# A change to a kernel

A Trainium2 kernel in raw Bass. Each change is traced through the code before it is run; then its result is given, and at the end why.

## The inputs

From the reference program:

~~~python
kernel_name = 'mk_adaln_ffn_d2_seqx_r8_c1b74d'
~~~

The reference program's inputs, by name, type and shape:

~~~text
x: float32 [16, 128, 128]
cond_256: float32 [16, 32]
L0_cond_Wqkv: float32 [384, 128]
L0_cond_bqkv: float32 [384]
L0_cond_Wout: float32 [128, 128]
L0_cond_bout: float32 [128]
L0_cond_Wc1: float32 [128, 160]
L0_cond_bc1: float32 [128]
L0_cond_Wc2: float32 [16, 128]
L0_cond_bc2: float32 [16]
L0_cond_We1: float32 [128, 32]
L0_cond_be1: float32 [128]
L0_cond_We2: float32 [128, 128]
L0_cond_be2: float32 [128]
L0_cond_ln_g: float32 [128]
L0_cond_ln_b: float32 [128]
L0_ffn_w_q: float32 [128, 2048]
L0_ffn_bn_gamma: float32 [2048]
L0_ffn_bn_beta: float32 [2048]
L0_ffn_keys: float32 [8, 32, 2, 128]
L0_ffn_down_embed: float32 [1024, 128]
L0_ffn_up_embed: float32 [1024, 128]
L1_cond_rms_w: float32 [128]
L1_cond_wg_W: float32 [128, 8]
L1_cond_wg_b: float32 [8]
L1_cond_gg_W: float32 [32, 8]
L1_cond_gg_b: float32 [8]
L1_cond_W1: float32 [8, 128, 256]
L1_cond_b1: float32 [8, 256]
L1_cond_W2: float32 [8, 256, 256]
L1_cond_b2: float32 [8, 256]
L1_cond_W3: float32 [8, 256, 128]
L1_cond_b3: float32 [8, 128]
L1_ffn_Wg: float32 [128, 8]
L1_ffn_W1: float32 [8, 128, 512]
L1_ffn_b1: float32 [8, 512]
L1_ffn_W2: float32 [8, 512, 128]
L1_ffn_b2: float32 [8, 128]
~~~

## The kernel

This version passes the check below. Parts that the changes do not touch are left out, as marked.

~~~python
from contextlib import ExitStack
import numpy as np
import concourse.bass as bass
from concourse import mybir
F32 = mybir.dt.float32
U32 = mybir.dt.uint32
ALU = mybir.AluOpType
ACT = mybir.ActivationFunctionType
AX_X = mybir.AxisListType.X
P = 128
B = 16
NH, HD = 16, 8
# ... lines 13 to 15 left out
PH = 8
NK = 32
NE = 8
# ... lines 19 to 22 left out
RING = 8
COLS_A = dict(wqT=128, wkT=128, wvT=128, bq=1, bk=1, head_of=16, woT=128, wo=128, wc1T=128, wc2T=16,
              we2T=128, peT=128, ident=128, bout=1, bc1=1, be1=1, gamma=16, beta=16, keysT=512)
# ... lines 26 to 44 left out
def program(nc, xtok, xT, pA, pL, pC, pR, p8, wq, wqT, down, up, w1, w2, w3, f1, f2, out):
# ... lines 46 to 51 left out
    with ExitStack() as ctx:
        def sb(name, shape, dt=F32):
            return ctx.enter_context(nc.sbuf_tensor(name, shape, dt))
        def sem(name):
            return ctx.enter_context(nc.semaphore(name))
        x_all = sb("x_all", [P, B, P])
        x1T_all = sb("x1T_all", [P, TOK])
        downT = sb("downT", [P, NK * NK])
        up_sb = sb("up_sb", [P, PH, P])
# ... lines 61 to 67 left out
        ident = sb("ident", [P, P])
# ... lines 69 to 76 left out
        region = sb("region", [P, 2 * RING, 1024])
        flat = region[:, :, :].rearrange("p a n -> p (a n)")
        used = [0]
        def part(n):
            used[0] += n
            assert used[0] <= 2 * RING * 1024
# ... lines 83 to 116 left out
        S = [region[:, n, :] for n in range(RING)]
        E = [region[:, RING + n, :] for n in range(RING)]
        x1s = [sb(f"x1s{a}", [P, P]) for a in range(2)]
        sim = [sb(f"sim{a}", [P, 16, NK]) for a in range(2)]
        top_keys = sb("top_keys", [P, 16, 8])
        pairs = sb("pairs", [P, PH, 8, 8])
        top = [sb(f"top{a}", [P, PH, 8]) for a in range(2)]
        neg_max = [sb(f"neg_max{a}", [P, PH]) for a in range(2)]
        dtop = sb("dtop", [P, PH, 8])
# ... lines 126 to 131 stand in the diff
        G = [G_both[:, 1024 * a:1024 * a + 1024] for a in range(2)]
        D = [W_both[:, 512 * r:512 * r + 512] for r in range(FG)]
        ET = [G_both[:, 512 * r:512 * r + 512] for r in range(FG)]
        o_c, T = W_both[:, :], G_both[:, :]
        PT = sb("PT", [P, 1024])
        x2s = [sb(f"x2s{a}", [P, P]) for a in range(2)]
# ... lines 138 to 154 left out
        besti = sb("besti", [P, 2, 8], U32)
        bestf = sb("bestf", [P, 2, 8])
        pick = sb("pick", [P, 2, NE])
        cw = sb("cw", [P, 2, NE])
        cwT = sb("cwT", [NE, 2 * P])
        unused = sb("unused", [P, 1])
# ... lines 161 to 166 stand in the diff
        pe_setup, dve_setup, act_setup, pool_setup = (sem(n + "_setup") for n in ("pe", "dve", "act", "pool"))
        pe_norm, dve_norm, pool_norm, act_norm = (sem(n + "_norm") for n in ("pe", "dve", "pool", "act"))
        s_x = sem("s_x")
        s_qk, s_proj = sem("s_qk"), sem("s_proj")
        s_q, s_kh = sem("s_q"), sem("s_kh")
        s_vst, s_v, s_vs = sem("s_vst"), sem("s_v"), sem("s_vs")
        s_tanh, s_coh, s_tl = sem("s_tanh"), sem("s_coh"), sem("s_tl")
        s_ec, s_cden = sem("s_ec"), sem("s_cden")
        s_S, s_mx, s_D, s_E, s_T, s_ET, s_pv = (sem("att_" + n) for n in ("S", "mx", "D", "E", "T", "ET", "pv"))
# ... lines 176 to 179 left out
        t_top, t_ez, t_zs, t_rz = (sem("t_" + n) for n in ("top", "ez", "zs", "rz"))
        t_Hp, t_G = sem("t_Hp"), sem("t_G")
        t_P, t_Tp, t_PT, t_x2p, t_x2, t_xst, t_ssq, t_trp, t_x2T = (
            sem("t_" + n) for n in ("P", "Tp", "PT", "x2p", "x2", "xst", "ssq", "trp", "x2T"))
        h_S, h_E, h_me, h_w = sem("h_S"), sem("h_E"), sem("h_me"), sem("h_w")
        e_h1, e_r1, e_h2, e_r2, e_hf, e_g = (sem("e_" + n) for n in ("h1", "r1", "h2", "r2", "hf", "g"))
        e_y, e_acc = sem("e_y"), sem("e_acc")
# ... lines 187 to 189 left out
        g_cw, g_cwTp, g_cwT, g_bias, g_badd, g_cTp, g_cT = (
            sem("g_" + n) for n in ("cw", "cwTp", "cwT", "bias", "badd", "cTp", "cT"))
        tables = sem("tables")
        g_out = sem("g_out")
        def wait(eng, s, value):
            if not isinstance(value, int) or value > 0:
                eng.wait_ge(s, value)
        def col(ap, i):
            return ap[:, ds(i, 1)] if not isinstance(i, int) else ap[:, i:i + 1]
        def cols(ap, i, n=P):
            return ap[:, ds(i * n, n)] if not isinstance(i, int) else ap[:, i * n:(i + 1) * n]
        def tile_of(ap, t):
            if isinstance(t, int):
                return ap[:, t, :]
            return ap[:, ds(t, 1), :].rearrange("p a n -> p (a n)")
        block = ctx.enter_context(nc.Block())
        @block.sync
        def _(sp):
# ... lines 208 to 213 left out
            sp.dma_start(ident[:, :], pA[:, A_AT["ident"][0]:A_AT["ident"][1]]).then_inc(ld_l, 16)
# ... lines 215 to 217 left out
            for dst, src in ((downT[:, :], down), (x_all[:, :, :], xtok.rearrange("b s e -> s b e")),
# ... lines 219 to 228 left out
            def store(Gn):
                sp.wait_ge(e_acc, 16 * Gn + 16)
# ... lines 231 to 237 left out
        def _(pool):
# ... lines 239 to 249 left out
            def values(b):
# ... lines 251 to 253 left out
                pool.tensor_tensor(heads(v_aug)[:, :, 0:HD], heads(v_stage), heads(R("bv")), ALU.add).then_inc(s_v, 1)
# ... lines 255 to 260 left out
            def head_keys(b):
                pool.wait_ge(s_q, b + 1)
                for r in range(FG):
                    wait(pool, s_S, FG * (b - 1) + r + 1)
                    pool.tensor_tensor(k_heads[:, 512 * r:512 * r + 512].rearrange("p (g n) -> p g n", g=FG),
                                       kT.unsqueeze(1).broadcast_to([P, FG, P]),
                                       A("head_of", FG * r, FG * r + FG).unsqueeze(2).broadcast_to([P, FG, P]),
                                       ALU.mult).then_inc(s_kh, 1)
            def stage_x1(t, a):
                wait(pool, t_Hp, 2 * t - 2)
                pool.tensor_copy(x1s[a][:, :], cols(x1T_all, t)).then_inc(t_x1s, 1)
# ... lines 272 to 279 left out
            def attend(b, more):
# ... lines 281 to 283 left out
                if more:
# ... lines 285 to 295 left out
            def pair_scores(t, a, h):
                hs = 8 * t + h
                if h == 0:
                    pool.wait_ge(t_simr, t + 1)
                wait(pool, h_me, hs - RING + 1)
                pool.tensor_tensor(
                    S[h].rearrange("p (i j) -> p i j", i=NK),
                    sim[a][:, h, :].unsqueeze(2).broadcast_to([P, NK, NK]),
# ... lines 304 to 311 stand in the diff
                pool.tensor_copy(tile_of(x_all, t), x2s[a][:, :]).then_inc(t_xst, 1)
            for c in range(4):
                pool.wait_ge(dve_norm, NORM_DVE.index(f"vareps{c}") + 1)
                pool.tensor_tensor(rstd[:, 4 * c:4 * c + 4], small[:, 4 * c:4 * c + 4], mhalf[:, 0:4],
                                   ALU.pow).then_inc(pool_norm, 1)
            def turn(g, peer, new, more=True):
                t = 2 * g
                if peer and new:
                    pair_scores(t, 0, 7)
                if new:
                    weigh(t - 1, 1)
                if more:
                    stage_x1(t + 2, 0)
                if new:
# ... lines 326 to 328 left out
                if not peer:
# ... lines 330 to 333 left out
                if more:
# ... lines 335 to 337 left out
                if more:
# ... lines 339 to 348 left out
            turn(NG - 1, True, True, more=False)
            turn(NG, False, True, more=False)
        @block.tensor
        def _(pe):
            def mm(o, l, r, start=True, stop=True):
                return pe.matmul(o, l, r, start=start, stop=stop)
# ... lines 355 to 357 left out
            mm(bank(7, 0, B), C("wc1c"), C("csT")).then_inc(pe_setup, 1)
            mm(bank(6, 0, B), C("we1T"), C("csT")).then_inc(pe_setup, 1)
            pe.wait_ge(dve_setup, DVE_SETUP.index("gate_rhs") + 1)
            mm(bank(5, 0, P), ones[0:CD, :], gate_rhs[0:CD, :]).then_inc(pe_setup, 1)
            pe.wait_ge(act_setup, 1)
            mm(banks[0:B, 1, 0:P], thT[:, 0:B], A("we2T")).then_inc(pe_setup, 1)
            def project(b):
                pe.wait_ge(s_x, b + 1)
                wait(pe, s_q, b)
                mm(bank(0, 0, P), A("wqT"), xTs)
                mm(bank(0, P, 2 * P), A("wkT"), xTs).then_inc(s_qk, 1)
                wait(pe, s_tanh, b)
                mm(bank(7, 0, P), xTs, A("wvT"))
                mm(bank(7, P, 2 * P), A("wc1T"), xTs).then_inc(s_proj, 1)
            def coherence(b):
                pe.wait_ge(s_tanh, b + 1)
                wait(pe, s_tl, b)
                mm(bank(1, 0, NH), thT, A("wc2T")).then_inc(s_coh, 1)
            def scores(b, r):
# ... lines 377 to 379 left out
                mm(bank(2 + r), qT, k_heads[:, 512 * r:512 * r + 512]).then_inc(s_S, 1)
            def transposes(b, r):
                pe.wait_ge(s_E, FG * b + r + 1)
                for g in range(FG):
                    m = pe.transpose(banks[:, 2 + r, P * g:P * g + P], D[r][:, P * g:P * g + P], A("ident"))
                m.then_inc(s_T, 1)
            def values(b, r):
                pe.wait_ge(s_ET, FG * b + r + 1)
                for g in range(FG):
                    h = FG * r + g
                    m = mm(bank(6, 9 * h, 9 * h + 9), ET[r][:, P * g:P * g + P], v_aug[:, 9 * h:9 * h + 9])
                m.then_inc(s_pv, 1)
            def out_T(b):
                pe.wait_ge(s_os, b + 1)
                pe.transpose(bank(6, 144, 272), o_s, A("ident")).then_inc(s_oTp, 1)
            def out_proj(b):
                pe.wait_ge(s_oT, b + 1)
                mm(bank(6, 144, 272), A("woT"), oT).then_inc(s_x1p, 1)
            def out_query(c, to):
                mm(bank(to), A("wo"), wq_sb[:, 512 * c:512 * c + 512]).then_inc(pe_setup, 1)
            def first_inputs(c):
# ... lines 401 to 407 left out
                mm(bank(c), x1s[0][:, :], downT[:, 512 * c:512 * c + 512]).then_inc(t_Hp, 1)
            def attend(b, more, project_more, first=False):
                transposes(b, 0)
                transposes(b, 1)
                if not more:
# ... lines 413 to 425 left out
                if more:
# ... lines 427 to 431 left out
                mm(bank(6, 384, 512), ones, v_aug.rearrange("p (h d) -> p h d", d=9)[:, :, 0:HD]).then_inc(s_vs, 1)
                for r in range(FG):
                    values(b, r)
                    if more and r < FG - 1:
# ... lines 436 to 438 left out
                if more:
# ... lines 440 to 445 left out
            pe.transpose(bank(1, 0, B), field_b[0:B, :], A("ident")[0:B, 0:B]).then_inc(pe_setup, 1)
# ... lines 447 to 449 left out
            mm(banks[0:B, 6, 0:P], fpT, A("peT")).then_inc(pe_setup, 1)
            out_query(1, 3)
            pe.wait_ge(dve_setup, DVE_SETUP.index("fa") + 1)
            pe.transpose(bank(1, 0, B), fa[0:B, :], A("ident")[0:B, 0:B]).then_inc(pe_setup, 1)
# ... lines 454 to 469 left out
            def cov_U(c):
                mm(bank(2 + c), cov, U[:, 512 * c:512 * c + 512]).then_inc(pe_norm, 1)
            def variance(c):
                wait_norm(f"T{c}")
                for k in range(4):
                    m = mm(bank(2 + c, k, k + 1), T[:, P * (4 * c + k):P * (4 * c + k + 1)], ones[:, 0:1])
                m.then_inc(pe_norm, 1)
            def folded_keys(c):
                wait_norm(f"ka{c}")
                for k in range(4 * c, 4 * c + 4):
                    m = mm(bank(2 + c // 2, NK * (k % 8), NK * (k % 8) + NK), wqT_sb[:, P * k:P * k + P],
# ... lines 481 to 484 left out
            mm(bank(7, 0, P), mean_bc, A("ident")).then_inc(pe_norm, 1)
            pe.wait_ge(s_x1, B)
            for t in range(B):
                if t % 4 == 0:
                    wait_norm(f"centred{t // 4}")
                m = mm(bank(6, 0, P), o_c[:, P * t:P * t + P], o_c[:, P * t:P * t + P],
# ... lines 491 to 500 left out
            mm(bank(7), ones, kb, start=True, stop=False)
# ... lines 502 to 506 left out
            wait_norm("weff1")
            mm(bank(7), x1neg, weff[:, :], start=False, stop=True).then_inc(pe_norm, 1)
            def key_scores(t, a):
                pe.wait_ge(t_x1s, t + 1)
                wait(pe, t_simr, t)
# ... lines 512 to 531 stand in the diff
                    m = mm(bank(6, 0, P), PT[:, P * c:P * c + P], up_sb[:, c, :], start=(c == 0), stop=(c == 7))
                m.then_inc(t_x2p, 1)
            def x2_T(t, a):
                pe.wait_ge(t_x2, t + 1)
                pe.transpose(bank(6, P, 2 * P), x2s[a][:, :], ident[:, :]).then_inc(t_trp, 1)
            def gate1(Gn):
                pe.wait_ge(t_x2T, 2 * Gn + 2)
                wait(pe, g_badd, 2 * Gn)
                for a in range(2):
                    m = mm(bank(7, 8 * a, 8 * a + 8), x2T[:, P * a:P * a + P], L("wgr"))
                m.then_inc(g_g1p, 1)
            def gate2(Gn):
                pe.wait_ge(g_cT, Gn + 1)
                for a in range(2):
                    m = mm(bank(7, 8 * a, 8 * a + 8), cT[:, P * a:P * a + P], L("wgf"))
                m.then_inc(g_g2p, 1)
            def weights_cwT(n):
                pe.wait_ge(g_cw, n + 1)
                for a in range(2):
                    m = pe.transpose(banks[0:NE, 7, P * a:P * a + P], cw[:, a, :], ident[:, :])
                m.then_inc(g_cwTp, 1)
            def weighted_bias(n, name):
                lo, hi = E_AT[name]
                pe.wait_ge(g_cwT, n + 1)
                for a in range(2):
                    m = mm(bank(7, 256 + P * a, 384 + P * a), cwT[:, P * a:P * a + P], epack[:, lo:hi])
                m.then_inc(g_bias, 1)
            def hidden1(Gn, e):
# ... lines 560 to 563 left out
                for n in range(2):
                    m = mm(bank(2, 256 * n, 256 * n + 256), w1_sb[:, e, P * n:P * n + P], x2T[:, :])
                m.then_inc(e_h1, 1)
            def hidden2(Gn, e):
                pe.wait_ge(e_r1, 8 * Gn + e + 1)
                wait(pe, e_r2, 8 * Gn + e)
                for n in range(2):
                    for k in range(2):
                        m = mm(bank(3, 256 * n, 256 * n + 256), w2_sb[:, e, k, P * n:P * n + P], H1[e % 2][:, k, :],
# ... lines 573 to 583 stand in the diff
                for b in range(2):
                    if e == 0:
                        pe.wait_ge((e_r1, e_r2)[b], 8 * Gn + 8)
                    else:
                        pe.wait_ge(e_g, 16 * Gn + 2 * e - 1 + b)
                    for f in range(2 * b, 2 * b + 2):
                        m = mm(bank(2 + b, 256 * (f % 2), 256 * (f % 2) + 256), f1_sb[:, e, P * f:P * f + P], cT[:, :])
                    m.then_inc(e_hf, 1)
            def sum_T(Gn):
                pe.wait_ge(e_acc, 16 * Gn + 8)
                for a in range(2):
                    m = pe.transpose(bank(7, P * a, P * a + P), acc[:, a, :], ident[:, :])
# ... lines 596 to 602 left out
            key_scores(0, 0)
            key_scores(1, 1)
            def turn(g, peer, new, old, more=True):
                t, G1, G2 = 2 * g, g - 1, g - 2
                for s in range(16):
                    if s < 4 and old:
# ... lines 609 to 614 stand in the diff
                        weights_cwT(2 * G2 + 1)
# ... lines 616 to 622 stand in the diff
                        key_scores(t + 2, 0)
                    if s == 4 and new:
                        gate1(G1)
                        hidden1(G1, 0)
                    if s == 4 and old:
                        outputs2(G2, 7)
                    if 4 <= s < 12 and new:
                        e = s - 4
                        if e < 7:
# ... lines 632 to 637 stand in the diff
                    if s == 8 and new:
                        weights_cwT(2 * G1)
# ... lines 640 to 647 stand in the diff
                            x2_T(t, 0)
                        if new:
                            outputs1(G1, 7)
                        if peer:
# ... lines 652 to 669 stand in the diff
            with pe.Fori(2, NG - 1) as g:
                turn(g, True, True, True)
            turn(NG - 1, True, True, True, more=False)
            turn(NG, False, True, True, more=False)
            turn(NG + 1, False, False, True, more=False)
        @block.scalar
        def _(act):
            act.wait_ge(pe_setup, 2)
            act.activation(thT[:, 0:B], bank(6, 0, B), ACT.Relu, bias=A("be1")).then_inc(act_setup, 1)
            def projected(b):
# ... lines 680 to 686 left out
                act.activation(v_stage, bank(7, 0, P), ACT.Copy).then_inc(s_vst, 1)
                wait(act, s_coh, b)
                act.activation(thT, bank(7, P, 2 * P), ACT.Tanh, bias=col(hidb, b)).then_inc(s_tanh, 1)
            def exps(b, r):
                act.wait_ge(s_D, FG * b + r + 1)
                act.activation(D[r], D[r], ACT.Exp, scale=float(HD) ** -0.5).then_inc(s_E, 1)
            def probs_T(b, r):
                act.wait_ge(s_T, FG * b + r + 1)
                wait(act, s_pv, FG * (b - 1) + r + 1)
                act.activation(ET[r], bank(2 + r), ACT.Copy).then_inc(s_ET, 1)
            def out_T(b):
                act.wait_ge(s_oTp, b + 1)
                wait(act, s_x1p, b)
                act.activation(oT, bank(6, 144, 272), ACT.Copy, accum_out=col(o_sum, b)).then_inc(s_oT, 1)
# ... lines 701 to 704 left out
            def out_query(c):
                act.wait_ge(pe_setup, PE_SETUP.index(f"U{c}") + 1)
                act.activation(U[:, 512 * c:512 * c + 512], bank((2, 3, 1, 0)[c]), ACT.Copy).then_inc(act_setup, 1)
            def attend(b, more, project_more, first=False):
# ... lines 709 to 721 left out
                act.activation(ec, tl, ACT.Exp, scale=-1.0).then_inc(s_ec, 1)
                if more:
# ... lines 724 to 731 left out
            act.activation(field_a[0:B, :], banks[0:B, 6, 0:P], ACT.Exp, bias=small[0:B, 10:11],
# ... lines 733 to 741 left out
            attend(B - 1, False, False)
            out_T(B - 1)
            out_x1(B - 1)
            def exp_pairs(t, a, h):
                hs = 8 * t + h
# ... lines 747 to 773 stand in the diff
            def squares(t, a):
                act.wait_ge(t_x2, t + 1)
                wait(act, t_ssq, t)
                act.activation(square[:, :], x2s[a][:, :], ACT.Square, accum_out=ssq[:, a:a + 1]).then_inc(t_ssq, 1)
            def x2_T(t, a, Gn):
                act.wait_ge(t_trp, t + 1)
                wait(act, e_h1, 8 * Gn)
                act.activation(x2T[:, P * a:P * a + P], bank(6, P, 2 * P), ACT.Copy).then_inc(t_x2T, 1)
# ... lines 782 to 788 left out
            def sum_T(Gn):
                act.wait_ge(g_cTp, Gn + 1)
                wait(act, e_hf, 16 * Gn)
                act.activation(cT[:, :], bank(7, 0, 256), ACT.Copy).then_inc(g_cT, 1)
# ... lines 793 to 795 left out
            def gate2_exp(Gn):
                act.wait_ge(g_g2p, Gn + 1)
                act.activation(lexp[:, :, :].rearrange("p a e -> p (a e)"), bank(7, 0, 16), ACT.Exp,
                               scale=-1.0).then_inc(g_exp2, 1)
# ... lines 800 to 806 left out
            def hidden_f(Gn, e):
                for b in range(2):
                    act.wait_ge(e_hf, 16 * Gn + 2 * e + b + 1)
                    if b == 0:
                        wait(act, e_y, 16 * Gn + 8 + e - 1)
                    for f in range(2 * b, 2 * b + 2):
                        m = act.activation(HF[e % 2][:, f, :], bank(2 + b, 256 * (f % 2), 256 * (f % 2) + 256),
                                           ACT.Gelu_apprx_tanh, bias=L("bf", 4 * e + f, 4 * e + f + 1))
                    m.then_inc(e_g, 1)
# ... lines 816 to 822 stand in the diff
            exp_top(0)
            for h in range(4):
                exp_pairs(0, 0, h)
            EXPS = {4: [5], 5: [6, 7], 6: [8], 7: [9, 10], 8: [11, 12], 9: [13], 10: [14, 15], 11: [16, 17],
                    12: [18, 19]}
            def turn(g, peer, new, old, more=True):
                t, G1, G2 = 2 * g, g - 1, g - 2
                for s in range(16):
# ... lines 831 to 837 stand in the diff
                    if s == 4 and peer:
                        exp_pairs(t, 0, 4)
                    if s == 4 and new:
                        hidden1(G1, 0)
                    if s == 4 and peer:
                        exp_top(t + 1)
                    if 4 <= s < 11 and new:
# ... lines 845 to 862 stand in the diff
                        squares(t, 0)
                    if s == 12 and new:
# ... lines 865 to 876 stand in the diff
                turn(g, True, True, True)
            turn(NG - 1, True, True, True, more=False)
            turn(NG, False, True, True, more=False)
            turn(NG + 1, False, False, True, more=False)
        @block.vector
        def _(v):
# ... lines 883 to 890 left out
            v.tensor_tensor(gate_rhs[0:CD, :].rearrange("p (b o) -> p b o", b=B), cs, gg, ALU.mult).then_inc(dve_setup, 1)
            v.wait_ge(pe_setup, 1)
            v.tensor_scalar(hidb, bank(7, 0, B), A("bc1"), None, ALU.add).then_inc(dve_setup, 1)
            v.tensor_tensor(gate_rows, R("wgb"), R("ggb"), ALU.add).then_inc(dve_setup, 1)
            setup_done("gate_rows")
            v.wait_ge(pe_setup, PE_SETUP.index("gate_bias") + 1)
            v.tensor_tensor(gate_bias[:, :, :], bank(5, 0, P).rearrange("p (b o) -> p b o", b=B),
                            gate_rows.unsqueeze(1).broadcast_to([P, B, NE]), ALU.add).then_inc(dve_setup, 1)
            v.wait_ge(pe_setup, PE_SETUP.index("field2") + 1)
            v.tensor_tensor(field_a[0:B, :], banks[0:B, 1, 0:P], R("be2", B), ALU.add).then_inc(dve_setup, 1)
# ... lines 901 to 905 left out
            v.tensor_scalar(small[0:B, 8:9], small[0:B, 7:8], 1e-5, None, ALU.add).then_inc(dve_setup, 1)
            v.wait_ge(pool_setup, 5)
            v.tensor_scalar(field_b[0:B, :], field_a[0:B, :], small[0:B, 6:7], small[0:B, 9:10],
                            ALU.subtract, ALU.mult).then_inc(dve_setup, 1)
            setup_done("f3")
            v.tensor_tensor(field_a[0:B, :], field_b[0:B, :], R("ln_g", B), ALU.mult).then_inc(dve_setup, 1)
            setup_done("f4g")
            v.tensor_tensor(field_b[0:B, :], field_a[0:B, :], R("ln_b", B), ALU.add).then_inc(dve_setup, 1)
# ... lines 914 to 916 left out
            v.tensor_reduce(small[0:B, 10:11], banks[0:B, 6, 0:P], AX_X, ALU.max, negate=True).then_inc(dve_setup, 1)
# ... lines 918 to 920 left out
            v.tensor_scalar(fa[0:B, :], field_a[0:B, :], small[0:B, 12:13], FIELD, ALU.mult, ALU.mult).then_inc(dve_setup, 1)
# ... lines 922 to 942 left out
            def attend(b, more):
                v.wait_ge(s_coh, b + 1)
                wait(v, s_ec, b)
                v.tensor_tensor(tl, bank(1, 0, NH), R("bc2"), ALU.add).then_inc(s_tl, 1)
                if more:
                    shifted_scores(b + 1)
                v.wait_ge(s_ec, b + 1)
                v.tensor_scalar(cden, ec, 1e-8 / (1 - FIELD), (1 + 1e-8) / (1 - FIELD), ALU.mult, ALU.add).then_inc(s_cden, 1)
# ... lines 951 to 953 left out
                v.tensor_tensor(zden.unsqueeze(2), o9[:, :, HD:HD + 1], cden.unsqueeze(2), ALU.mult).then_inc(s_zd, 1)
# ... lines 955 to 957 left out
                v.tensor_tensor(o_n.rearrange("p (h d) -> p h d", d=HD), o9[:, :, 0:HD],
                                rz_att.unsqueeze(2).broadcast_to([P, NH, HD]), ALU.mult).then_inc(s_on, 1)
# ... lines 960 to 963 left out
                v.scalar_tensor_tensor(o_s, bank(6, 384, 512), col(fas, b), o_n, ALU.mult, ALU.add).then_inc(s_os, 1)
# ... lines 965 to 974 left out
            v.tensor_reduce(small[:, 16:17], o_sum, AX_X, ALU.add).then_inc(dve_norm, 1)
            norm_done("mean_col")
            v.tensor_scalar(mean_bc, ones, small[:, 16:17], 1.0 / TOK, ALU.mult, ALU.mult).then_inc(dve_norm, 1)
# ... lines 978 to 984 left out
            v.tensor_reduce(small[:, 17:18], x1_sum, AX_X, ALU.add).then_inc(dve_norm, 1)
            norm_done("x1mean")
            v.tensor_scalar(x1neg, ones, small[:, 17:18], -1.0 / TOK, ALU.mult, ALU.mult).then_inc(dve_norm, 1)
            k3 = lambda ap: ap.rearrange("p (c k) -> p c k", k=NK)
            v.tensor_tensor(k3(kb), k3(A("keysT")), A("beta").unsqueeze(2).broadcast_to([P, 16, NK]), ALU.mult).then_inc(dve_norm, 1)
            v.wait_ge(ld_l, 48)
            v.tensor_scalar(L("wgr"), L("wgr"), L("rms"), None, ALU.mult).then_inc(dve_norm, 1)
            v.wait_ge(pe_norm, NORM_PE.index("cov") + 1)
            v.tensor_scalar(cov, bank(6, 0, P), 1.0 / TOK, None, ALU.mult).then_inc(dve_norm, 1)
            def products(c):
                v.wait_ge(pe_norm, NORM_PE.index(f"CU{c}") + 1)
                v.tensor_tensor(T[:, 512 * c:512 * c + 512], bank(2 + c), U[:, 512 * c:512 * c + 512],
                                ALU.mult).then_inc(dve_norm, 1)
            def variance(c):
                v.wait_ge(pe_norm, NORM_PE.index(f"var{c}") + 1)
                v.tensor_scalar(small[:, 4 * c:4 * c + 4], bank(2 + c, 0, 4), 1e-5, None, ALU.add).then_inc(dve_norm, 1)
            def scaled_keys(c):
                v.wait_ge(pool_norm, c + 1)
                v.tensor_tensor(scale_a[:, 4 * c:4 * c + 4], rstd[:, 4 * c:4 * c + 4], A("gamma", 4 * c, 4 * c + 4),
                                ALU.mult).then_inc(dve_norm, 1)
                norm_done(f"scale{c}")
                v.tensor_tensor(k3(ka[:, P * c:P * c + P]), k3(A("keysT", P * c, P * c + P)),
                                scale_a[:, 4 * c:4 * c + 4].unsqueeze(2).broadcast_to([P, 4, NK]), ALU.mult).then_inc(dve_norm, 1)
# ... lines 1008 to 1022 left out
            def key_sums(t, a):
                v.wait_ge(t_simp, t + 1)
                wait(v, h_S, 8 * t - 8)
                v.tensor_tensor(sim[a][:, :, :].rearrange("p c k -> p (c k)"), bank(6), sim_bias[:, :],
                                ALU.add).then_inc(topk, 1)
# ... lines 1028 to 1033 left out
            def pair_sums():
                v.wait_ge(topk, 2)
                v.tensor_tensor(pairs[:, :, :, :],
                                top_keys[:, 0:PH, :].unsqueeze(3).broadcast_to([P, PH, 8, 8]),
                                top_keys[:, PH:16, :].unsqueeze(2).broadcast_to([P, PH, 8, 8]), ALU.add).then_inc(topk, 1)
            def top_pairs(t, a):
                v.wait_ge(topk, 3)
                for h in range(PH):
                    m = v.max(top[a][:, h, :], pairs[:, h, :, :].rearrange("p a b -> p (a b)"))
# ... lines 1043 to 1046 left out
                v.tensor_scalar(neg_max[a][:, :].unsqueeze(2), top[a][:, :, 0:1], -1.0, None, ALU.mult).then_inc(t_sim, 1)
                wait(v, t_ez, t)
                v.tensor_tensor(dtop[:, :, :], top[a][:, :, :], top[a][:, :, 0:1].broadcast_to([P, PH, 8]),
                                ALU.subtract).then_inc(t_top, 1)
            def top_sums(t, a):
                v.wait_ge(t_ez, t + 1)
# ... lines 1053 to 1078 stand in the diff
                v.tensor_scalar(msq[:, :], ssq[:, :], 1.0 / P, 1e-6, ALU.mult, ALU.add).then_inc(g_msq, 1)
            def logits(Gn):
                v.wait_ge(g_rms, Gn + 1)
                v.wait_ge(g_g1p, Gn + 1)
                wait(v, g_exp1, Gn)
                for a in range(2):
                    m = v.scalar_tensor_tensor(lg[:, a, :], bank(7, 8 * a, 8 * a + 8), rms[:, a:a + 1],
                                               tile_of(gate_bias, 2 * Gn + a), ALU.mult, ALU.add)
# ... lines 1087 to 1094 left out
            def exp_sum(Gn):
                v.wait_ge(g_exp1, Gn + 1)
                v.tensor_reduce(lsum[:, :], lexp[:, :, :], AX_X, ALU.add).then_inc(gate, 2)
# ... lines 1098 to 1100 left out
            def probabilities():
                v.wait_ge(gate, 5)
                v.tensor_tensor(prob[:, :, :], lexp[:, :, :], lmax[:, :].unsqueeze(2).broadcast_to([P, 2, NE]),
                                ALU.mult).then_inc(gate, 1)
            def sigmoid_den(Gn):
                v.wait_ge(g_exp2, Gn + 1)
                v.tensor_scalar(lg[:, :, :], lexp[:, :, :], 1.0, None, ALU.add).then_inc(gate, 5)
# ... lines 1108 to 1120 left out
            def index_values():
                v.wait_ge(gate, 8)
                v.tensor_copy(bestf[:, :, :], besti[:, :, :]).then_inc(gate, 1)
            def picks(n):
                v.wait_ge(gate, 9)
                wait(v, g_cwTp, n)
                wait(v, e_acc, 8 * n)
                for a in range(2):
                    v.scalar_tensor_tensor(pick[:, a, :], iota8[:, :], bestf[:, a, 0:1], prob[:, a, :], ALU.is_equal, ALU.mult)
                for a in range(2):
                    m = v.scalar_tensor_tensor(cw[:, a, :], iota8[:, :], bestf[:, a, 1:2], prob[:, a, :], ALU.is_equal, ALU.mult)
                m.then_inc(gate, 1)
            def gate_weights():
                v.wait_ge(gate, 10)
                v.sem_clear(gate)
                v.tensor_tensor(cw[:, :, :], cw[:, :, :], pick[:, :, :], ALU.add).then_inc(g_cw, 1)
            def weights_T(n):
                v.wait_ge(g_cwTp, n + 1)
                wait(v, g_bias, n)
                v.tensor_copy(cwT[:, :], banks[0:NE, 7, 0:2 * P]).then_inc(g_cwT, 1)
            def add_bias(Gn, layer):
                dst = (acc, acc_f)[layer]
                v.wait_ge(g_bias, 2 * Gn + layer + 1)
                v.wait_ge(e_acc, 16 * Gn + 8 * layer + 5)
                v.tensor_tensor(dst[:, :, :], bank(7, 256, 512).rearrange("p (a n) -> p a n", a=2), dst[:, :, :],
                                ALU.add).then_inc(g_badd, 1)
            def add_expert(Gn, n):
                e, layer = n % 8, n // 8
                v.wait_ge(e_y, 16 * Gn + n + 1)
                if n == 0:
                    wait(v, g_cTp, Gn)
                if n == 8:
                    wait(v, g_out, 32 * Gn)
                    v.wait_ge(t_xst, 2 * Gn + 2)
                if e == 0:
                    v.wait_ge(g_cw, 2 * Gn + 1 + layer)
                elif e == 5:
                    v.wait_ge(g_badd, 2 * Gn + 1 + layer)
                else:
# ... lines 1160 to 1166 stand in the diff
                        base = tile_of(x_all, 2 * Gn + a) if n == 8 else dst[:, a, :]
                        m = v.scalar_tensor_tensor(dst[:, a, :], y, weight, base, ALU.mult, ALU.add)
                m.then_inc(e_acc, 1)
            key_sums(0, 0)
            top_keys_of(0, 0)
            pair_sums()
            top_pairs(0, 0)
# ... lines 1174 to 1190 stand in the diff
                        mean_square(G1)
                    if s == 4 and more:
                        key_sums(t + 2, 0)
# ... lines 1194 to 1199 stand in the diff
                        add_peer(t - 1, 1)
                    if s == 11 and peer:
                        add_peer(t, 0)
                    if new:
                        if s == 6:
                            probabilities()
                            two_best()
                        if s == 9:
                            weights_T(2 * G1)
                        if s == 11:
                            add_bias(G1, 0)
# ... lines 1211 to 1227 stand in the diff
                            logit_max()
                            minus_logit_max()
                        if s == 5:
                            exp_sum(G1)
                            exp_recip()
                        if s == 6:
                            two_best_at()
                            index_values()
                            picks(2 * G1)
                            gate_weights()
# ... lines 1238 to 1253 stand in the diff
                        if s == 10:
# ... lines 1255 to 1260 stand in the diff
                            top_sums(t + 1, 1)
            turn(0, True, False, False)
            turn(1, True, True, False)
            with v.Fori(2, NG - 1) as g:
                turn(g, True, True, True)
            turn(NG - 1, True, True, True, more=False)
            turn(NG, False, True, True, more=False)
            turn(NG + 1, False, False, True, more=False)
def kernel(**inputs):
# ... lines 1270 to 1283 left out
    pA = side(dict(
# ... lines 1285 to 1287 left out
        peT=pe.T, ident=_np.eye(P, dtype=f32), bout=c0("bout"), bc1=c0("bc1"), be1=c0("be1"),
# ... lines 1289 to 1314 left out
~~~

## The check

Each version is built for the chip and then run in the instruction-level simulator with its race detector on. The run must end, and the outputs must be finite and agree with the reference within bounds. A version can fail by a data race, a semaphore race, a deadlock, NaN or inf, wrong values, a read of memory that it has not written, or a refusal by the build. The simulator fills memory that was never written with NaN and refuses most reads of bytes that still belong to an earlier tile.

## Change 1, to the kernel above

~~~diff
--- before.py
+++ after.py
@@ -126,6 +126,7 @@
         etop = sb("etop", [P, PH, 8])
         zsum = sb("zsum", [P, PH])
         rz = [sb(f"rz{a}", [P, PH]) for a in range(2)]
+        rz_rel = [sb(f"rz_rel{a}", [P, PH]) for a in range(2)]
         W_both = sb("W_both", [P, 2048])
         G_both = sb("G_both", [P, 2048])
         W = [W_both[:, 1024 * a:1024 * a + 1024] for a in range(2)]
@@ -161,6 +162,7 @@
         banks = ctx.enter_context(nc.psum_tensor("banks", [P, 8, 512], F32))
         def bank(n, a=0, b=512):
             return banks[:, n, a:b]
+        masked = banks[:, 0:2, :].rearrange("p c n -> p (c n)")
         ld_a, ld_c, ld_r, ld_x0, ld_x, ld_wq, ld_wqT = (
             sem("ld_" + n) for n in ("a", "c", "r", "x0", "x", "wq", "wqT"))
         ld_w, ld_l = sem("ld_w"), sem("ld_l")
@@ -304,8 +306,8 @@
                     sim[a][:, PH + h, :].unsqueeze(1).broadcast_to([P, NK, NK]),
                     ALU.add).then_inc(h_S, 1)
             def weigh(t, a):
-                pool.wait_ge(h_w, 8 * t + 8)
-                pool.wait_ge(t_G, t + 1)
+                pool.wait_ge(h_w, 7 * t + 7)
+                pool.wait_ge(t_G, 2 * t + 2)
                 pool.tensor_tensor(W[a], W[a], G[a], ALU.mult).then_inc(t_P, 1)
             def keep_x2(t, a):
                 pool.wait_ge(t_x2, t + 1)
@@ -512,20 +514,20 @@
                 wait(pe, t_x2T, t - 2)
                 mm(bank(6), x1s[a][:, :], weff[:, :]).then_inc(t_simp, 1)
             def expert_inputs(t, a, c):
-                if c == 0:
-                    wait(pe, t_G, t)
-                    wait(pe, t_PT, t - 1)
-                mm(bank(c), x1s[a][:, :], downT[:, 512 * c:512 * c + 512]).then_inc(t_Hp, 1)
-            def weights_T(t, a):
+                wait(pe, t_G, 2 * t + c)
+                if a == 1:
+                    wait(pe, t_PT, 2 * t)
+                mm(bank(5), x1s[a][:, :], downT[:, 512 * c:512 * c + 512]).then_inc(t_Hp, 1)
+            def weights_T(t, a, c):
                 pe.wait_ge(t_P, t + 1)
                 if a == 1:
-                    pe.wait_ge(t_G, min(t + 2, B) if isinstance(t, int) else t + 2)
-                wait(pe, t_PT, t)
-                for c in range(8):
-                    m = pe.transpose(bank(c // 4, P * (c % 4), P * (c % 4) + P), W[a][:, P * c:P * c + P], ident[:, :])
+                    pe.wait_ge(t_G, min(2 * t + 4, 2 * B) if isinstance(t, int) else 2 * t + 4)
+                wait(pe, t_PT, 2 * t + c)
+                for k in range(4):
+                    m = pe.transpose(bank(5, P * k, P * k + P), W[a][:, 512 * c + P * k:512 * c + P * k + P], ident[:, :])
                 m.then_inc(t_Tp, 1)
             def peer_out(t):
-                pe.wait_ge(t_PT, t + 1)
+                pe.wait_ge(t_PT, 2 * t + 2)
                 wait(pe, t_x2T, t)
                 wait(pe, t_simr, min(t + 3, B) if isinstance(t, int) else t + 3)
                 for c in range(8):
@@ -573,11 +575,10 @@
                                start=(k == 0), stop=(k == 1))
                 m.then_inc(e_h2, 1)
             def outputs(Gn, n, weights, hidden, e, parts):
-                wait(pe, e_acc, 16 * Gn + n - 1)
+                wait(pe, e_acc, 16 * Gn + n)
                 for a in range(2):
                     for c in range(parts):
-                        m = mm(bank(4 + n % 2, P * a, P * a + P),
-                               hidden[:, c, P * a:P * a + P], weights[:, e, c, :],
+                        m = mm(bank(4, P * a, P * a + P), hidden[:, c, P * a:P * a + P], weights[:, e, c, :],
                                start=(c == 0), stop=(c == parts - 1))
                 m.then_inc(e_y, 1)
             def hidden_f(Gn, e):
@@ -609,6 +610,8 @@
                         hidden_f(G2, s + 4)
                     if s == 3 and new:
                         x2_T(t - 1, 1)
+                    if s == 1 and new:
+                        weights_T(t - 1, 1, 0)
                     if s < 4 and old:
                         outputs2(G2, s + 3)
                     if s == 0 and old:
@@ -616,7 +619,7 @@
                     if s == 2 and old:
                         weighted_bias(2 * G2 + 1, "b2f")
                     if s == 1 and new:
-                        weights_T(t - 1, 1)
+                        weights_T(t - 1, 1, 1)
                     if s == 2 and new:
                         peer_out(t - 1)
                     if s == 4 and more:
@@ -632,6 +635,8 @@
                             hidden1(G1, e + 1)
                         if e >= 2:
                             outputs1(G1, e - 2)
+                        if s == 10 and peer:
+                            weights_T(t, 0, 1)
                         hidden2(G1, e)
                         if e == 7:
                             outputs1(G1, 6)
@@ -640,8 +645,10 @@
                     if s == 10 and new:
                         weighted_bias(2 * G1, "b3")
                     if s == 9 and peer:
-                        weights_T(t, 0)
+                        weights_T(t, 0, 0)
                     if s == 10 and peer:
+                        if not new:
+                            weights_T(t, 0, 1)
                         peer_out(t)
                     if s == 12:
                         if peer:
@@ -652,18 +659,18 @@
                             expert_inputs(t + 1, 1, 0)
                         if new:
                             sum_T(G1)
-                        if peer:
-                            expert_inputs(t + 1, 1, 1)
-                        if new:
                             gate2(G1)
                             hidden_f(G1, 0)
-                    if s == 13 and more:
-                        key_scores(t + 3, 1)
+                    if s == 14 and more:
+                        expert_inputs(t + 2, 0, 0)
                     if s > 12 and new:
                         hidden_f(G1, s - 12)
                         outputs2(G1, s - 13)
+                    if s == 13 and peer:
+                        expert_inputs(t + 1, 1, 1)
                     if s == 14 and more:
-                        expert_inputs(t + 2, 0, 0)
+                        key_scores(t + 3, 1)
+                    if s == 15 and more:
                         expert_inputs(t + 2, 0, 1)
             turn(0, True, False, False)
             turn(1, True, True, False)
@@ -747,27 +754,20 @@
                 act.wait_ge(h_S, hs + 1)
                 if h == 0:
                     act.wait_ge(t_top, t + 1)
-                wait(act, h_w, hs - RING + 1)
+                wait(act, h_me, hs - RING + 1)
                 act.activation(E[h], S[h], ACT.Exp, bias=neg_max[a][:, h:h + 1]).then_inc(h_E, 1)
-            def first_weights(t, a):
-                act.wait_ge(h_me, 8 * t + 1)
-                act.wait_ge(t_rz, t + 1)
-                act.wait_ge(h_w, 8 * t)
-                wait(act, t_Tp, t - 1)
-                act.activation(W[a], E[0], ACT.Copy, scale=rz[a][:, 0:1]).then_inc(h_w, 1)
             def exp_top(t):
                 act.wait_ge(t_top, t + 1)
                 wait(act, t_zs, t)
                 act.activation(etop[:, :, :], dtop[:, :, :], ACT.Exp).then_inc(t_ez, 1)
-            def expert_inputs(t, a):
-                act.wait_ge(t_Hp, 2 * t + 2)
+            def expert_inputs(t, a, c, n=5):
+                act.wait_ge(t_Hp, 2 * t + c + 1)
                 wait(act, t_P, t - 1)
-                act.activation(G[a], banks[:, 0:2, :].rearrange("p c n -> p (c n)"),
-                               ACT.Gelu_apprx_tanh).then_inc(t_G, 1)
-            def weights_T(t):
-                act.wait_ge(t_Tp, t + 1)
+                act.activation(G[a][:, 512 * c:512 * c + 512], bank(n), ACT.Gelu_apprx_tanh).then_inc(t_G, 1)
+            def weights_T(t, c):
+                act.wait_ge(t_Tp, 2 * t + c + 1)
                 wait(act, t_x2p, t)
-                act.activation(PT[:, :], banks[:, 0:2, :].rearrange("p c n -> p (c n)"), ACT.Copy).then_inc(t_PT, 1)
+                act.activation(PT[:, 512 * c:512 * c + 512], bank(5), ACT.Copy).then_inc(t_PT, 1)
             def load_table(function, n):
                 wait(act, tables, n)
                 act.activation(unused[:, :], ident[:, 0:1], function).then_inc(tables, 1)
@@ -816,7 +816,8 @@
             act.wait_ge(ld_l, 48)
             load_table(ACT.Gelu_apprx_tanh, 0)
             act.wait_ge(pe_norm, NORM_PE.index("var3") + 1)
-            expert_inputs(0, 0)
+            expert_inputs(0, 0, 0, n=0)
+            expert_inputs(0, 0, 1, n=1)
             act.wait_ge(pe_norm, NORM_PE.index("weff0") + 1)
             act.activation(weff[:, 0:256], bank(2, 0, 256), ACT.Copy).then_inc(act_norm, 1)
             load_table(ACT.Exp, 1)
@@ -831,7 +832,8 @@
                     if s < 4 and old:
                         hidden_f(G2, s + 4)
                     if s == 1 and new:
-                        weights_T(t - 1)
+                        weights_T(t - 1, 0)
+                        weights_T(t - 1, 1)
                     if s == 3 and new:
                         x2_T(t - 1, 1, G1)
                         squares(t - 1, 1)
@@ -845,18 +847,18 @@
                         hidden1(G1, s - 3)
                     if s == 5 and new:
                         gate1_exp(G1)
+                    if s == 10 and peer:
+                        weights_T(t, 1)
                     if s == 11 and more:
                         exp_top(t + 2)
                     if peer:
                         for h in EXPS.get(s, []):
                             if h < 16 or more:
                                 exp_pairs(t + h // 8, h // 8 % 2, h % 8)
-                    if s == 9 and peer:
-                        first_weights(t + 1, 1)
                     if 4 <= s < 12 and new:
                         hidden2(G1, s - 4)
                     if s == 9 and peer:
-                        weights_T(t)
+                        weights_T(t, 0)
                     if s == 12 and peer:
                         x2_T(t, 0, g)
                         wait(act, g_msq, g)
@@ -865,12 +867,16 @@
                         sum_T(G1)
                         gate2_exp(G1)
                         load_table(ACT.Gelu_apprx_tanh, g + 1)
+                    if s == 12 and peer:
+                        expert_inputs(t + 1, 1, 0)
+                    if s == 14 and more:
+                        expert_inputs(t + 2, 0, 0)
                     if s >= 12 and new:
                         hidden_f(G1, s - 12)
-                    if s == 12 and peer:
-                        expert_inputs(t + 1, 1)
-                    if s == 14 and more:
-                        expert_inputs(t + 2, 0)
+                    if s == 13 and peer:
+                        expert_inputs(t + 1, 1, 1)
+                    if s == 15 and more:
+                        expert_inputs(t + 2, 0, 1)
             turn(0, True, False, False)
             turn(1, True, True, False)
             with act.Fori(2, NG - 1) as g:
@@ -1053,26 +1059,32 @@
                 v.tensor_reduce(zsum[:, :], etop[:, :, :], AX_X, ALU.add).then_inc(t_zs, 1)
                 v.wait_ge(t_zs, t + 1)
                 v.reciprocal(rz[a][:, :], zsum[:, :]).then_inc(t_rz, 1)
+                v.wait_ge(t_rz, 2 * t + 1)
+                v.tensor_scalar(rz_rel[a][:, :], rz[a][:, :], zsum[:, 0:1], None, ALU.mult).then_inc(t_rz, 1)
             def mask(t, a, h):
                 hs = 8 * t + h
                 v.wait_ge(h_E, hs + 1)
-                v.scalar_tensor_tensor(E[h], S[h], top[a][:, h, 7:8], E[h], ALU.is_ge, ALU.mult).then_inc(h_me, 1)
+                if h == 0:
+                    wait(v, t_Tp, 2 * t - 2)
+                    v.scalar_tensor_tensor(W[a], S[h], top[a][:, h, 7:8], E[h], ALU.is_ge, ALU.mult).then_inc(h_me, 1)
+                    return
+                if h == 1:
+                    v.wait_ge(t_G, 2)
+                wait(v, h_w, 7 * t + h - 1)
+                v.scalar_tensor_tensor(masked, S[h], top[a][:, h, 7:8], E[h], ALU.is_ge, ALU.mult).then_inc(h_me, 1)
             def add_weights(t, a, h):
-                hs = 8 * t + h
-                v.wait_ge(h_me, hs + 1)
-                if h == 0:
-                    v.wait_ge(t_rz, t + 1)
-                    wait(v, t_Tp, t - 1)
-                    v.tensor_scalar(W[a], E[h], rz[a][:, 0:1], None, ALU.mult).then_inc(h_w, 1)
-                else:
-                    v.wait_ge(h_w, hs)
-                    v.scalar_tensor_tensor(W[a], E[h], rz[a][:, h:h + 1], W[a], ALU.mult, ALU.add).then_inc(h_w, 1)
+                v.wait_ge(h_me, 8 * t + h + 1)
+                if h == 1:
+                    v.wait_ge(t_rz, 2 * t + 2)
+                v.scalar_tensor_tensor(W[a], masked, rz_rel[a][:, h:h + 1], W[a], ALU.mult, ALU.add).then_inc(h_w, 1)
             def add_peer(t, a):
                 v.wait_ge(t_x2p, t + 1)
                 wait(v, t_xst, t - 1)
                 wait(v, t_ssq, t - 1)
                 wait(v, t_trp, t - 1)
-                v.tensor_tensor(x2s[a][:, :], bank(6, 0, P), tile_of(x_all, t), ALU.add).then_inc(t_x2, 1)
+                v.wait_ge(t_rz, 2 * t + 2)
+                v.scalar_tensor_tensor(x2s[a][:, :], bank(6, 0, P), rz[a][:, 0:1], tile_of(x_all, t),
+                                       ALU.mult, ALU.add).then_inc(t_x2, 1)
             def mean_square(Gn):
                 v.wait_ge(t_ssq, 2 * Gn + 2)
                 wait(v, g_rms, Gn)
@@ -1160,7 +1172,7 @@
                     v.wait_ge(e_acc, 16 * Gn + n)
                 dst = (acc, acc_f)[layer]
                 for a in range(2):
-                    y, weight = bank(4 + n % 2, P * a, P * a + P), cw[:, a, e:e + 1]
+                    y, weight = bank(4, P * a, P * a + P), cw[:, a, e:e + 1]
                     if n == 0:
                         m = v.tensor_scalar(dst[:, a, :], y, weight, None, ALU.mult)
                     else:
@@ -1174,17 +1186,14 @@
             key_sums(1, 1)
             top_keys_of(1, 1)
             top_sums(0, 0)
-            ADDS = {6: [0], 7: [1], 8: [2], 9: [3], 10: [4], 11: [5], 14: [8], 15: [9]}
-            OLD_ADDS = {0: [10], 1: [11], 2: [12], 3: [13], 4: [14, 15]}
+            ADDS1 = {6: 0, 7: 1, 8: 2, 9: 3, 10: 4, 11: 5, 12: 7}
+            ADDS2, OLD_ADDS2 = {14: 8, 15: 9}, {0: 10, 1: 11, 2: 12, 3: 13, 4: 14}
             def turn(g, peer, new, old, more=True):
                 t, G1, G2 = 2 * g, g - 1, g - 2
                 for s in range(16):
                     if s == 12:
-                        if peer:
-                            add_weights(t + 1, 1, 3)
                         if new:
                             add_expert(G1, 6)
-                            add_expert(G1, 7)
                     if s == 4 and peer:
                         top_pairs(t + 1, 1)
                     if s == 4 and new:
@@ -1194,6 +1203,17 @@
                         top_keys_of(t + 2, 0)
                     if peer:
                         mask(t + s // 8, s // 8, s % 8)
+                    if old and s in OLD_ADDS2:
+                        add_expert(G2, OLD_ADDS2[s])
+                    if new and s == 14:
+                        index_values()
+                        picks(2 * G1 + 1)
+                        gate_weights()
+                    if new and s in ADDS2:
+                        add_expert(G1, ADDS2[s])
+                    if peer:
+                        if s % 8:
+                            add_weights(t + s // 8, s // 8, s % 8)
                     if s == 3 and peer:
                         pair_sums()
                     if s == 3 and new:
@@ -1211,17 +1231,10 @@
                         if s == 13:
                             sigmoid_den(G1)
                             sigmoid()
-                        if s == 14:
-                            index_values()
-                            picks(2 * G1 + 1)
-                    if s == 14 and more:
+                    if s == 15 and more:
                         top_keys_of(t + 3, 1)
                     if s == 3 and old:
                         add_bias(G2, 1)
-                    if peer and s not in (0, 9, 12):
-                        add_weights(t + (s - 1) // 8, (s - 1) // 8, (s - 1) % 8)
-                    if new and s == 0:
-                        add_weights(t - 1, 1, 7)
                     if new:
                         if s == 4:
                             logits(G1)
@@ -1238,16 +1251,12 @@
                         if s == 13:
                             two_best()
                             two_best_at()
-                        if s == 14:
-                            gate_weights()
                     if s == 1 and old:
                         weights_T(2 * G2 + 1)
-                    if old:
-                        for n in OLD_ADDS.get(s, []):
-                            add_expert(G2, n)
-                    if new:
-                        for n in ADDS.get(s, []):
-                            add_expert(G1, n)
+                    if old and s == 4:
+                        add_expert(G2, 15)
+                    if new and s in ADDS1:
+                        add_expert(G1, ADDS1[s])
                     if more:
                         if s == 9:
                             pair_sums()
@@ -1255,6 +1264,7 @@
                             top_pairs(t + 2, 0)
                         if s == 13:
                             top_sums(t + 2, 0)
+                        if s == 14:
                             key_sums(t + 3, 1)
                     if peer:
                         if s == 6:
~~~

### Trace

1. The diff, in order.
- `rz_rel`: two new SBUF tiles [128, 8] fp32, 32 bytes per partition each.
- `masked`: a view of PSUM banks 0 and 1, 1024 fp32 wide.
- Pool `weigh`: waits become `h_w` 7t+7 and `t_G` 2t+2.
- PE `expert_inputs` and `weights_T`: both now in halves through bank 5 (`expert_inputs` was in halves already); `t_G`, `t_Tp` and `t_PT` now count 2 per tile. `peer_out` waits for `t_PT` 2t+2.
- PE `outputs`: bank 4 only, wait `e_acc` 16Gn+n instead of n-1.
- PE `turn`: `weights_T` halves at s=1 and s=9/10, `expert_inputs` at s=12, 13, 14, 15, `key_scores(t + 3, 1)` moved to s=14.
- ACT: `exp_pairs` waits on `h_me`; `first_weights` is removed; gelu and PT copies are halved; `turn` is rearranged.
- DVE: `rz_rel` is computed, `mask` writes W[a] or `masked`, `add_weights` covers h≥1, `add_peer` scales by `rz[a][:, 0:1]`, `add_expert` reads bank 4.
- DVE `turn`: `ADDS`/`OLD_ADDS` become `ADDS1`, `ADDS2`, `OLD_ADDS2`; several calls move within a slot or between slots.

2. Are the new weights the same arithmetic? `rz_rel` is rz[h]·zsum[0], so W = m0 + Σ m_h·zsum0/zsum_h, and `add_peer` multiplies by rz[0] = 1/zsum0. The product restores Σ m_h/zsum_h. The values agree.

3. Are `rz` and `rz_rel` ordered? The reciprocal is increment 2t+1 of `t_rz`, and `v.wait_ge(t_rz, 2 * t + 1)` precedes the product, which is increment 2t+2. Both readers wait for 2t+2. VectorE needs such a wait even within one engine, and it is there. `rz[0]` of tile t is read by `add_peer` at s=11 and rewritten by `top_sums(t + 2, 0)` at s=13, with a VectorE wait between them: `add_weights` at s=12 waits for the `h_me` increment of the s=12 `mask`, which is issued after `add_peer`.

4. Is `masked` legal and ordered? The Trainium skill's PSUM page allows VectorE to write PSUM in a 4-byte dtype and to take at most one tensor input from PSUM. `mask` reads S and E from SBUF; `add_weights` reads `masked` plus W from SBUF. Both are legal. For t=0, h=1, `v.wait_ge(t_G, 2)` lets ACT finish the first gelus out of banks 0 and 1. For h=2, `wait(v, h_w, 7 * t + h - 1)` gives 1, the add of h=1. For t=1, h=1 it gives 7, the last add of tile 0. `add_weights` waits for `h_me` 8t+h+1. No other printed main-loop user of banks 0 and 1 remains.

5. W[a] reuse: `mask` h=0 waits for `t_Tp` 2t-2. For t=2 that is 2, both halves of tile 0's transposes. For t=3 it is 4, tile 1. Closed. E[h] is reused after `h_me` hs-7, which is the mask of the same slot one tile earlier.

6. Bank 5 sequence on PE in a middle turn: PT(t-1) halves at s=1, PT(t) halves at s=9/10, inputs(t+1) halves at s=12/13, inputs(t+2) halves at s=14/15. Inputs(t+1, c) wait for `t_G` 2t+2+c and `t_PT` 2t+2, so both PT copies of tile t have left. Inputs(t+2, c) wait for `t_G` 2t+4+c. PT(t+1), c=0 waits for `t_G` 2t+6, both gelus of tile t+2. At the end `min(2 * t + 4, 2 * B)` caps the value at 32. ACT makes the matching reads in the same order.

7. Does the single bank 4 stall the PE? `outputs` n needs add n-1. Layer 0: output 7 at PE s=12 needs add 6, which DVE does at the start of s=12; output 6 at s=11 needs add 5 at DVE s=11 through `ADDS1`. Add 5 has e=5 and needs `g_badd` 2Gn+1. In slot 11 `add_bias(G1, 0)` stands in the `if new:` block, above `add_expert(G1, ADDS1[s])`. Its own wait, `e_acc` 16Gn+5, is met by add 4 at s=10. That order holds.

8. Layer 1 has the same shape: n=13 has e = 13 % 8 = 5 and layer = 1, so `add_expert` runs `elif e == 5: v.wait_ge(g_badd, 2 * Gn + 1 + layer)`, which is 2Gn+2. Who supplies that increment, and is it earlier in the queue? `OLD_ADDS2` is `{0: 10, 1: 11, 2: 12, 3: 13, 4: 14}`, so n=13 falls at s=3.

9. The new slot order on DVE for s=3 with old set: `mask`, then
`if old and s in OLD_ADDS2: add_expert(G2, OLD_ADDS2[s])`, then `add_weights`, `pair_sums`, `add_peer`, and only further down `if s == 3 and old: add_bias(G2, 1)`. That last line stayed as context. Previously the `OLD_ADDS` loop stood below `add_bias`; the change lifted it above.

10. Counting for the first old turn, g=2, G2=0. `add_bias(0, 0)` ran in turn 1 at s=11, so `g_badd` is 1. Its only printed increment is in `add_bias`, on the Vector queue. Next come `add_bias(0, 1)`, after the stalled instruction at s=3, and `add_bias(1, 0)` at s=11 of turn 2, later still. Add 13 waits for `g_badd` ≥ 2 and blocks the FIFO Vector queue in front of the instruction that would raise it.

11. Could an earlier layer-1 bias add have been issued? The printed turn has only the s=3 call for layer 1, and `add_bias` itself waits for `e_acc` 13, met only once add 12 at s=2 of that turn has run. None is issued earlier. Does PE reach that point, or does something stop it before? Outputs n=10 to 13 come at s=15 of turn 1 and s=0, 1, 2 of turn 2, each after its preceding add; DVE adds 10, 11 and 12 run at s=0, 1, 2. The Vector engine therefore arrives at add 13.

12. Remaining places. `key_scores(t + 3, 1)` at PE s=14 precedes `key_sums(t + 3, 1)` at DVE s=14 and `top_keys_of` at s=15, a consistent shift. In `ADDS2`, add 8 follows `gate_weights` in slot 14, so its `g_cw` 2Gn+2 wait is met. Add 7 at s=12 follows add 6. The omitted Pool order cannot be checked, but it does not increment `g_badd` in any printed line.

13. Weighing: arithmetic, bank reuse and semaphore counts close where printed. The self-wait in step 10 is independent of schedule: Vector would wait for its own later instruction in the first full turn, and PE would then stop at output n=14 waiting for `e_acc`. The forecast is a deadlock.

Verdict before the run: it deadlocks (chance of passing: 3 in 100).

### Result

The version deadlocked.

~~~text
DeadlockException: Deadlock detected!
simulate(): machine quiescent with 11 timeline(s) still parked — deadlock:
  Core 0: DVE waits for an instruction of its own.
  The program has branches, so an instruction said to be still to come may never run.
  Core 0: DVE is stuck at I-4463 (TensorScalarPtr, kernel.py:1180): g_badd (Sem190) is 1 and must be >= 2. DVE I-4491 (TensorTensor, kernel.py:1157) would add 1, but comes 10 instructions after this wait, on the same engine; 6 more instructions would add to it.
  Core 0: PL is stuck at I-5356 (FusedRegOps, just before kernel.py:314): t_x2 (Sem161) is 3 and must be >= 4. DVE I-4482 (TensorScalarPtr, kernel.py:1086) would add 1, but comes 8 instructions after I-4463, where DVE is stuck; 4 more instructions would add to it.
  Core 0: SP is stuck at I-5345 (FusedRegOps, just before kernel.py:234): e_acc (Sem177) is 13 and must be >= 16. DVE I-4408 (TensorScalarPtr, kernel.py:1180) adds 1 on each pass of its loop, and DVE is stuck in that loop at I-446
~~~

## Trying a fix

Steps 8 to 10 found it: DVE I-4463 is add 13, `g_badd` is 1 of 2, and I-4491 is `add_bias(G2, 1)` behind it. The repair must issue that bias add between adds 12 and 13; the layer-0 pair already stands in that order.

~~~diff
--- before.py
+++ after.py
@@ -1204,4 +1204,6 @@
                     if peer:
                         mask(t + s // 8, s // 8, s % 8)
+                    if s == 3 and old:
+                        add_bias(G2, 1)
                     if old and s in OLD_ADDS2:
                         add_expert(G2, OLD_ADDS2[s])
@@ -1234,6 +1236,4 @@
                     if s == 15 and more:
                         top_keys_of(t + 3, 1)
-                    if s == 3 and old:
-                        add_bias(G2, 1)
                     if new:
                         if s == 4:
~~~

At slot 3, `add_bias` needs `e_acc` 16Gn+13, given by add 12 at slot 2, and `g_bias` 2Gn+2, given by PE's `weighted_bias` at slot 2, which stands before `peer_out`. Neither needs a later Vector instruction, and no count changes. Add 13 then follows its increment. The remaining risk is a fault in the later turns that the stop hid, or one in the left-out lines; the printed slot order shows none. Chance of passing: 85 in 100.

The patched version passed the check.

The pass confirms that with `add_bias(G2, 1)` ahead of add 13 the run ends, without a race and with values within bounds; the patched version was not run on a chip. The patch cures the fault: one call moves, and no wait or count changes. In slot 3 the bias add now precedes add 13, `add_weights`, `pair_sums` and `add_peer`; no other order changes, and no part of the change is lost. The two hunks were tested together. The printed slots show no other place to mend.

## Why change 1 failed

The rule is in the code's waits plus the Trainium skill's statement that VectorE's queue is strict FIFO: an increment that an engine supplies to itself has to be issued before the wait for it. Before the change, `add_bias(G2, 1)` stood above the `OLD_ADDS` loop in the slot. A chip would hang as well, since the skill's debugging page lists unsatisfiable semaphore waits as a cause (not run).

The trace in hindsight. The forecast was right, and steps 8 to 10 decided it. The message's `e_acc` 13 bears out step 11's account that adds 10, 11 and 12 ran first. One detail of step 13 is false: PE does not get as far as output n=14. At s=3 its turn calls `x2_T(t - 1, 1)` above `outputs2(G2, s + 3)`, and `pe.wait_ge(t_x2, t + 1)` there wants `t_x2` 4, which `add_peer(t - 1, 1)` would supply behind the stuck add; the message gives `t_x2` as 3. The forecast does not rest on that detail. Step 12 left the Pool order open because its lines are left out; the result shows Pool parked for a Vector increment. Step 11 takes the PE order from calls to `outputs2`, whose body is not printed. The pass of the patched version, with only this call moved, bears out steps 2 to 7 as far as the check reaches.

To carry over. When calls are moved in an in-order engine queue, list every semaphore that each moved call waits on or increments, and confirm that each increment which a wait needs from that same engine is still issued before the wait, including special cases such as `e == 5`.
